# A change to a kernel

A Trainium2 kernel in raw Bass. Each change is traced through the code before it is run; then its result is given, and at the end why.

## The inputs

The reference program's inputs, by name, type and shape:

~~~text
L0_attn_x: float32 [8, 512, 128]
L0_attn_w_q: float32 [8, 8, 16]
L0_attn_w_k: float32 [8, 8, 16]
L0_attn_w_v: float32 [8, 8, 16]
L0_ffn_gate_w: float32 [128, 32]
L0_ffn_shared_gate_w: float32 [128, 256]
L0_ffn_shared_up_w: float32 [128, 256]
L0_ffn_shared_down_w: float32 [256, 128]
L0_ffn_routed_gate_w: float32 [32, 128, 256]
L0_ffn_routed_up_w: float32 [32, 128, 256]
L0_ffn_routed_down_w: float32 [32, 256, 128]
L0_c: float32 [8, 128]
L0_wmod: float32 [128, 768]
~~~

## The kernel

This version passes the check below. Parts that the changes do not touch are left out, as marked.

~~~python
from contextlib import ExitStack
import concourse.bass as bass
from concourse import mybir
F32 = mybir.dt.float32
BF16 = mybir.dt.bfloat16
I32 = mybir.dt.int32
ALU = mybir.AluOpType
ACT = mybir.ActivationFunctionType
AX = mybir.AxisListType
P = 128
D = 128
NB = 8
T = 512
TILES = T // P
HEADS = 16
HEAD_D = D // HEADS
E = 32
F = 256
FC = F // P
TOKENS = NB * T
PIECE = 32
PIECES = P // PIECE
BLOCKS = E + TOKENS // P - 1
PARTS = [0, E + 5, E + 12, BLOCKS]
BLOCKS_PER_LOAD = 8
SPARES, SPARES_FROM, SPARES_AHEAD = 5, 1, 3
RING = 24
TAILS_FROM = 8
AWAKE_BEFORE_TABLE, AWAKE_AFTER_TABLE = 6, 2
WARM_FIRST, WARM_AHEAD = 5, 2
CAP = TOKENS + P
C_BASE, C_XS, C_NUM, C_GATE = 0, D, 2 * D, 2 * D + 1
ROW = C_GATE + D
GAMMA = float(D) ** -0.5
EPS = 1e-5
FLOOR = 0.25
C_ID, C_UP, C_MASK, C_HEAD = 0, P, 2 * P, 3 * P
C_COS = 4 * P
C_SIN = C_COS + T
C_REV = C_SIN + T
C_ROW = C_REV + E
C_ALL = C_ROW + 1
class At:
    def __init__(self, k, i=None, period=4):
        self.k, self.i, self.period = k, i, period
    def __add__(self, n):
        return At(self.k + n, self.i, self.period)
    def count(self, per, extra):
        c = per * self.k + extra
        return c if self.i is None else self.i * (per * self.period) + c
    @property
    def number(self):
        return self.count(1, 0)
    def turn(self, ring, per=1, extra=0):
        c = per * (self.k // ring) + extra
        return c if self.i is None else self.i * (per * self.period // ring) + c
FIRST_STEP = -2
LAST = NB - 1
HALVED = LAST - 1
GATED = HALVED
LAYER_NORMS = {norm: n for n, norm in enumerate(
    (kind, k) for b in range(FIRST_STEP, NB + 1) for kind, k in ((0, b + 2), (1, b)) if 0 <= k < NB)}
def step_uses(b):
    return [
        ("p2", b - 1, 1), ("p3", b - 1, 2), ("s0", b - 2, 3), ("down", b - 3, 1), ("n1", b + 1, 2), ("pv", b, 1),
        ("p0", b, 0), ("q0", b + 1, 2), ("q1", b + 1, 3), ("k0", b + 1, 0), ("k1", b + 1, 1), ("s1", b - 2, 2),
        ("h2", b - 2, 3), ("p1", b, 0), ("n2", b - 1, 1), ("s2", b - 2, 2), ("s3", b - 2, 0)]
DRAIN_USES = [
    ("p2", LAST, 1), ("p3", LAST, 2), ("down", LAST - 2, 0), ("s0", LAST - 1, 3), ("h2", LAST - 1, 4), ("s1", LAST - 1, 5),
    ("s2", LAST - 1, 0), ("n2", LAST, 1), ("s3", LAST - 1, 2), ("down0", LAST - 1, 6), ("s0", LAST, 3), ("down1", LAST - 1, 5),
    ("h2", LAST, 4), ("s1", LAST, 1), ("s2", LAST, 0), ("down0", LAST, 6), ("s3", LAST, 2), ("down1", LAST, 3)]
USED_BANKS = 7
def places():
    made = [use for b in range(FIRST_STEP, NB) for use in step_uses(b) if 0 <= use[1] < NB] + DRAIN_USES
    used, place = [0] * USED_BANKS, {}
    for kind, k, bank in made:
        place[kind, k] = bank, used[bank]
        used[bank] += 1
    return place, used
PLACES, USES_OF_BANK = places()
SORT_STEPS = 3 + (E.bit_length() - 1) + 19
EXPERT_STEPS = 4
def place_of(kind, b):
    return PLACES[kind, b.k]
HALF = D // 2
PROJECTED = ("q0", "q1", "k0", "k1")
def halves(ap):
    return ap.rearrange("p (i two) -> p two i", two=2)
def block_program(nc, x, w_q, w_k, w_v, gate_w, sg_w, su_w, sd_w, rg_w, ru_w, rd_w, c, wmod, table, sel, out):
    with ExitStack() as ctx:
        def sb(name, shape, dt=F32):
            return ctx.enter_context(nc.sbuf_tensor(name, shape, dt))
        def sem(name):
            return ctx.enter_context(nc.semaphore(name))
        bank = [ctx.enter_context(nc.psum_tensor(f"bank{n}", [P, 512], F32)) for n in range(8)]
        gates = nc.dram_tensor("gates", (NB, 2 * D), F32).ap()
        sorted_rows = nc.dram_tensor("sorted_rows", ((E + 1) * CAP + P * PIECE, ROW), F32).ap()
# ... lines 98 to 100 left out
        w_v_full = sb("w_v_full", [P, D])
        w_router = sb("w_router", [P, E])
        mod_cols = sb("mod_cols", [P, 4, NB])
        ident_b = sb("ident_b", [P, P], BF16)
# ... lines 105 to 110 left out
        HALF_DOWN = E // 2 * FC * D
# ... lines 112 to 115 left out
        def carver(part):
            at = [0]
            def carve(*shape):
                n = 1
                for size in shape:
                    n *= size
                piece = part[:, at[0]:at[0] + n]
                at[0] += n
                names = "abc"[:len(shape)]
                return piece.rearrange(f"p ({' '.join(names)}) -> p {' '.join(names)}", **dict(zip(names, shape)))
            return carve
# ... lines 127 to 138 left out
        def spare_w(o, m):
            return spares[o % SPARES * (PIECES - 1) + m - 1]
# ... lines 141 to 145 left out
        normed2 = carve_late(TILES, D)
        ht2 = carve_late(2, T)
        sh_tanh = carve_late(2, T // 2)
        sh_silu = carve_late(2, T // 2)
        sh_act_t = carver(carve_late(2 * FC * T // 2))(2, FC, T // 2)
        w_qk = carve_late(2, D)
        w_sd_now = carve_late(FC * D)
        gated_sd = carver(qkt[:, 0].rearrange("p a t -> p (a t)"))(LAST + 1 - GATED, FC * D)
        last_act_t = carver(qkt[:, 1].rearrange("p a t -> p (a t)"))(2, FC * T // 2)
        stats = sb("stats", [P, 2, TILES, 6])
        mean_var = sb("mean_var", [P, NB + 1, TILES, 2])
        var_eps = sb("var_eps", [P, 2, TILES])
        rstd = sb("rstd", [P, 2, TILES])
        neg_mean = sb("neg_mean", [P, TILES])
        shift = sb("shift", [P, TILES])
        neg_max = sb("neg_max", [P, TILES])
        row_sum = sb("row_sum", [P, 2, TILES])
        row_inv = sb("row_inv", [P, TILES])
        top_logit = sb("top_logit", [P, 2, TILES])
        first = sb("first", [P, TILES])
        top_exp = sb("top_exp", [P, 2, TILES])
        half_col = sb("half_col", [P, 1])
        score = sb("score", [P, 2, TILES])
        counts = sb("counts", [P, 2, E])
        own_rank = sb("own_rank", [P, TILES, E])
        rank_own = sb("rank_own", [P, TILES])
        c_cols = sb("c_cols", [P, NB])
        c_exp = sb("c_exp", [P, NB])
        c_den = sb("c_den", [P, NB])
        c_inv = sb("c_inv", [P, NB])
        c_silu = sb("c_silu", [P, NB])
        g_over = sb("g_over", [NB, 2 * D])
        g_under = sb("g_under", [NB, 2 * D])
        g_rows = sb("g_rows", [NB, 2 * D])
        n_pad = sb("n_pad", [P, E], I32)
        n_pieces = sb("n_pieces", [P, E], I32)
        PAD = E // 2
        ends = sb("ends", [P, 2, PAD + E])
        before_me = sb("before_me", [P, E])
        blocks_before = sb("blocks_before", [P, E])
        own_before = sb("own_before", [P, 1])
# ... lines 187 to 214 left out
        w_rep = carve(3, D)
        ident = tab[:, C_ID:C_ID + P]
        cosines = tab[:, C_COS:C_SIN]
        sines = tab[:, C_SIN:C_REV]
# ... lines 219 to 239 left out
        CONSTS = 9
# ... lines 241 to 243 left out
        mod_full = sem("mod_full")
        mod_out = sem("mod_out")
        g_step = sem("g_step")
        G_STEPS = 5
        gates_kept = sem("gates_kept")
        rows_full = sem("rows_full")
        warm_made = sem("warm_made")
        rows_out_done = sem("rows_out_done")
        value_gates = sem("value_gates")
        w_made = sem("w_made")
        wv_ready = sem("wv_ready")
        stat_done = [sem("stat_done_first"), sem("stat_done_second")]
        aggr_done = [sem("aggr_done_first"), sem("aggr_done_second")]
        eps_done = sem("eps_done")
        rstd_done = sem("rstd_done")
        neg_mean_done = sem("neg_mean_done")
        shift_done = sem("shift_done")
        norm1_done = sem("norm1_done")
        norm2_done = sem("norm2_done")
        b_full = [sem(f"b_full{n}") for n in range(USED_BANKS)]
        b_out = [sem(f"b_out{n}") for n in range(USED_BANKS)]
        rot_done = sem("rot_done")
        s_full = sem("s_full")
        max_done = sem("max_done")
        exp_done = sem("exp_done")
        y_full = sem("y_full")
        inv_done = sem("inv_done")
        x2_done = sem("x2_done")
        r_full = sem("r_full")
        r_step = sem("r_step")
        top_done = sem("top_done")
# ... lines 275 to 277 left out
        rank_step = sem("rank_step")
        RANK_STEPS = 6
# ... lines 280 to 298 left out
        c_act = sem("c_act")
        c_afull = sem("c_afull")
        c_aout = sem("c_aout")
        c_dfull = sem("c_dfull")
        c_dout = sem("c_dout")
        unsorted = [sem(f"unsorted{n}") for n in range(4)]
        BANK = bank[0:USED_BANKS]
        BS = bank[4:6]
        BY = bank[6]
        BR = bank[7]
        RT = bank[0:2]
        RU = bank[2:5]
        RD = bank[5:7]
        RA = bank[7]
        logits = BR[:, 0:TILES * E].rearrange("p (j e) -> p j e", e=E)
        R0 = 256
        rank_ps = BR[:, R0:R0 + (TILES + 1) * E].rearrange("p (j e) -> p j e", e=E)
        def batches(step, between=lambda: None):
            for k in range(FIRST_STEP, NB):
                step(At(k))
                if k == -1:
                    between()
        def blocks(eng, step):
            part[:] = PARTS[0:2]
            for k in range(PARTS[0] - 3, PARTS[1] + 3):
                step(At(k))
            if eng is not nc.tensor:
                eng.wait_ge(expert_done, EXPERT_STEPS)
            used = eng.value_load(used_pieces[0:1, 0:1], min_val=0, max_val=pieces_in(BLOCKS))
            for n in range(1, len(PARTS) - 1):
                with eng.If(used > pieces_in(PARTS[n])):
                    part[:] = PARTS[n:n + 2]
                    for k in range(PARTS[n] - 3, PARTS[n + 1] + 3):
                        step(At(k))
        part = [0, 0]
        def part_start():
            return part[0]
        def part_end():
            return part[1]
        def in_part(b):
            return part[0] <= b.k < part[1]
        def in_range(b, n):
            return 0 <= b.k < n
        def overflow(b):
            return b.k - E
        def pieces_in(end):
            return PIECES * (end - E)
        def landed_rows(b):
            return sum(16 * (1 if k < E else PIECES) for k in range(b.k % RING, b.k + 1, RING))
        def row_starts(engine, rows, b, n):
            _, starts = nc.values_load_multi_w_load_instructions(
                rows[0:1, b:b + n], engines=[engine], min_val=0, max_val=(E + 1) * CAP + (P - 1) * PIECE,
                skip_runtime_bounds_check_because="DVE makes them from counts of at most TOKENS rows in E experts")
            return starts
        def down_uses(b, j):
            return f"down{j // 2}" if b.k >= HALVED else "down"
        def mean_var_of(b, n):
            return mean_var[:, NB if n else b.k]
        def layer_norm_turn(b, n):
            return LAYER_NORMS[n, b.k] + 1
        block = ctx.enter_context(nc.Block())
        def load_weight_rows(engine, m):
            for n, w in enumerate((w_q, w_k, w_v)):
                engine.dma_start(w_rep[m * HALF:(m + 1) * HALF, n],
                                 w.rearrange("q d h -> q (d h)").unsqueeze(1).broadcast_to([HEAD_D, HEADS // 2, D])
                                 ).then_inc(s_weights, 16)
        @block.sync
        def _(sp):
            sp.dma_start(c_cols[:, :], c.rearrange("b d -> d b"), allow_slow_non_contiguous=True).then_inc(s_c, 16)
            def load_x(b):
                sp.dma_start(tok[:, b, :, C_BASE:C_BASE + D], x_tok[:, b]).then_inc(s_x[b], 16)
# ... lines 370 to 384 left out
            sp.dma_start(tab[:, C_REV:], table[:, C_REV:]).then_inc(s_angles, 16)
            sp.dma_start(w_router[:, :], gate_w).then_inc(s_router, 16)
            for b in range(2, NB):
                load_x(b)
# ... lines 389 to 391 left out
            def load_up(e):
                sp.dma_start(w_gu[:, e:e + 8, 0:F], rg_w[e:e + 8].rearrange("e p n -> p e n")).then_inc(s_routed_w, 16)
                sp.dma_start(w_gu[:, e:e + 8, F:2 * F], ru_w[e:e + 8].rearrange("e p n -> p e n")).then_inc(s_routed_w, 16)
            def load_down(e):
                sp.dma_start(w_down[:, e:e + 8], rd_w[e:e + 8].rearrange("e (c p) n -> p e c n", p=P)
                             ).then_inc(s_down_w[e // 8], 16)
# ... lines 398 to 419 left out
            def room_for(b):
                if b.k >= RING:
                    o = b + -RING
                    sp.wait_ge(unsorted[o.k % 4], o.turn(4, 16, 16))
            def load_first(e):
                room_for(At(e))
                sp.dma_start(rows_in[:, e % RING], sorted_rows[(E - e) * P:(E - e + 1) * P, :]
                             ).then_inc(rows_in_s[e % RING], 16)
            def blank_tails(first, end):
                for row in row_starts(mybir.EngineType.SP, tail_row, first, end - first):
                    sp.dma_start(sorted_rows[bass.ds(row, PIECE)], sorted_rows[0:PIECE]).then_inc(tails_kept, 16)
            def load_overflow(first, end):
                sp.wait_ge(tails_kept, 16 * pieces_in(end))
                for k in range(first, end):
                    room_for(At(k))
                    for m, row in enumerate(row_starts(mybir.EngineType.SP, first_row, pieces_in(k), PIECES)):
                        sp.dma_start(rows_in[m * PIECE:(m + 1) * PIECE, k % RING], sorted_rows[bass.ds(row, PIECE), :]
                                     ).then_inc(rows_in_s[k % RING], 16)
# ... lines 438 to 445 left out
            def landed(end):
                for n in range(4):
                    sp.wait_ge(unsorted[n], 16 * len(range(n, end, 4)))
# ... lines 449 to 457 left out
        def _(pool):
# ... lines 459 to 466 left out
            def gates_joined():
                pool.wait_ge(g_step, 4)
                nc.gpsimd.tensor_tensor(g_rows[:, :], g_over[:, :], g_under[:, :], ALU.add).then_inc(g_step, 1)
            def casts():
                pool.wait_ge(s_ident, 16)
                pool.wait_ge(s_masks, 16)
                for made, column in ((ident_b, C_ID), (upper_b, C_UP), (mask_b, C_MASK)):
                    nc.gpsimd.tensor_copy(made[:, :], tab[:, column:column + P]).then_inc(consts_made, 1)
# ... lines 475 to 487 left out
            def value_weights(b):
                if b.k >= 2:
                    bk, before = place_of("pv", b + -2)
                    pool.wait_ge(b_full[bk], before + 1)
                pool.wait_ge(value_gates, b.k // (NB // 2) + 1)
                if b.k == 0:
                    pool.wait_ge(w_made, 5)
                nc.gpsimd.tensor_tensor(w_value[:, b.k % 2], w_v_full[:, :], gate_rows[:, b.k], ALU.mult
                                        ).then_inc(wv_ready, 1)
            def rotate(b, m):
                for n in (2 * m, 2 * m + 1):
                    bk, before = place_of(PROJECTED[n], b)
                    pool.wait_ge(b_out[bk], before + 1)
                if b.k >= 2:
                    pool.wait_ge(s_full, b.count(TILES, -TILES))
                nc.gpsimd.tensor_tensor(qkt[:, b.k % 2, m], rope_parts[:, 2 * m], rope_parts[:, 2 * m + 1], ALU.add
                                        ).then_inc(rot_done, 1)
            def gate_down(b, dest):
                if b.k == 0:
                    pool.wait_ge(s_shared_w, 48)
                    pool.wait_ge(rows_out_done, 16 * TILES)
                elif b.k < GATED:
                    bk, before = place_of("down", b + -1)
                    pool.wait_ge(b_full[bk], before + 1)
                nc.gpsimd.tensor_tensor(dest.rearrange("p (c n) -> p c n", c=FC), w_sd[:, :, :],
                                        tok[:, b.k, 0:1, C_GATE:C_GATE + D].broadcast_to([P, FC, D]), ALU.mult
                                        ).then_inc(sd_gated, 1)
# ... lines 515 to 556 left out
            def drain():
                last = At(LAST)
                pool.wait_ge(s_full, TILES * LAST)
                for b in range(GATED, NB):
                    gate_down(At(b), gated_sd[:, b - GATED])
                for j in range(TILES):
                    scatter(last + -3, j)
                rstd_of(last, 1)
                for b in range(LAST - 2, NB):
                    for j in range(TILES):
                        scatter(At(b), j)
# ... lines 568 to 570 left out
            def block_step(b):
                o = b + -2
                if in_part(o):
                    r = o.k % 4
                    pool.wait_ge(c_dout, o.count(1, 1))
                    nc.gpsimd.indirect_dma_start(
                        out=out_rows,
                        out_offset=bass.IndirectOffsetOnAxis(ap=rows_in[:, o.k % RING, C_NUM:C_NUM + 1].bitcast(I32), axis=0),
                        in_=rows_out[:, r], in_offset=None, bounds_check=TOKENS - 1, oob_is_err=False).then_inc(unsorted[r], 16)
            blocks(nc.gpsimd, block_step)
        @block.tensor
        def _(pe):
            def keep_warm(n):
                for _ in range(n):
                    nc.tensor.matmul(BS[1][:, 0:T // 2], normed2[:, 0], normed2[:, 0:2].rearrange("p j d -> p (j d)"), start=True, stop=True)
            pe.wait_ge(warm_made, 1)
            keep_warm(WARM_FIRST)
            pe.wait_ge(s_cond, 16)
            pe.wait_ge(c_step, 3)
            for n, part in enumerate((0, 1, 3, 4)):
                of_part = wmod_sb[:, part * D:(part + 1) * D]
                for m in range(2) if n < 2 else ():
                    nc.tensor.matmul(BR[m * HALF:(m + 1) * HALF, n * NB:(n + 1) * NB], of_part[:, m::2], c_silu[:, :],
                                     start=True, stop=True)
                if n >= 2:
                    last = nc.tensor.matmul(BR[:, n * NB:(n + 1) * NB], of_part, c_silu[:, :], start=True, stop=True)
            last.then_inc(mod_full, 1)
            def gate_columns():
                pe.wait_ge(s_cond_gates, 16)
                for n, part in enumerate((2, 5)):
                    last = nc.tensor.matmul(BY[0:NB, n * D:(n + 1) * D], c_silu[:, :], wmod_sb[:, part * D:(part + 1) * D],
                                            start=True, stop=True)
                last.then_inc(gate_full, 1)
            def bank_for(kind, b):
                bk, before = place_of(kind, b)
                if before:
                    pe.wait_ge(b_out[bk], before)
                elif bk == 6:
                    pe.wait_ge(x2_done, NB)
                elif bk >= 4:
                    pe.wait_ge(exp_done, NB * TILES)
                return BANK[bk], b_full[bk]
            def read_out(kind, b):
                bk, before = place_of(kind, b)
                pe.wait_ge(b_out[bk], before + 1)
            def normed_t(b):
                pe.wait_ge(norm1_done, b.count(1, 1))
                to, full = bank_for("n1", b)
                for j in range(TILES):
                    last = nc.tensor.transpose(to[:, j * P:(j + 1) * P], normed[:, b.k % 2, j], ident)
                last.then_inc(full, 1)
            def project(b, n):
# ... lines 623 to 628 left out
                for part in range(2):
                    cols = slice(part * T // 2, (part + 1) * T // 2)
                    for m, (to, full) in enumerate(banks):
                        rows = slice(m * HALF, (m + 1) * HALF)
                        last = nc.tensor.matmul(to[:, cols], w_qk[rows, n], ht[rows, b.k % 2, cols], start=True, stop=True)
                        if part:
                            last.then_inc(full, 1)
            def project_values(b):
                pe.wait_ge(wv_ready, b.count(1, 1))
                to, full = bank_for("pv", b)
                for j in range(TILES):
                    last = nc.tensor.matmul(to[:, j * D:(j + 1) * D], ht[:, b.k % 2, j * P:(j + 1) * P],
                                            w_value[:, b.k % 2], start=True, stop=True)
                last.then_inc(full, 1)
            def scores(b, j):
                if j == 0:
                    pe.wait_ge(rot_done, b.count(2, 2))
                if b.k > 0 or j >= 2:
                    pe.wait_ge(exp_done, b.count(TILES, j - 1))
                nc.tensor.matmul(BS[j % 2][:, 0:(j + 1) * P], qkt[:, b.k % 2, 0, j * P:(j + 1) * P],
                                 qkt[:, b.k % 2, 1, 0:(j + 1) * P], start=True, stop=True)
                nc.tensor.matmul(BS[j % 2][:, j * P:(j + 1) * P], ident_b[:, :], mask_b[:, :],
                                 start=False, stop=True, skip_group_check=True).then_inc(s_full, 1)
            def probs_turned(b, j):
                pe.wait_ge(exp_done, b.count(TILES, j + 1))
                to, full = bank_for(f"p{j}", b)
                for k in range(j + 1):
                    last = nc.tensor.transpose(to[:, k * P:(k + 1) * P], probs[:, j % 2, k * P:(k + 1) * P], ident)
                last.then_inc(full, 1)
            def values(b, j):
                read_out(f"p{j}", b)
                if j == 0:
                    bk, before = place_of("pv", b)
                    pe.wait_ge(b_out[bk], before + 1)
                if j == 0 and b.k > 0:
                    pe.wait_ge(x2_done, b.count(1, 0))
                if j == 0 and b.k == 0:
                    pe.wait_ge(value_gates, 1)
                for k in range(j + 1):
                    last = nc.tensor.matmul(BY[:, j * D:(j + 1) * D], probs_t[:, j % 2, k],
                                            values_of[:, b.k % 2, k], start=(k == 0), stop=(k == j))
                last.then_inc(y_full, 1)
            def second_t(b):
                pe.wait_ge(norm2_done, b.count(1, 1))
                to, full = bank_for("n2", b)
                for j in range(TILES):
                    last = nc.tensor.transpose(to[:, j * P:(j + 1) * P], normed2[:, j], ident)
                last.then_inc(full, 1)
            def route(b):
                if b.k == 0:
                    pe.wait_ge(s_router, 16)
                    pe.wait_ge(value_gates, 2)
                read_out("n2", b)
                if b.k > 0:
                    pe.wait_ge(rank_step, b.count(RANK_STEPS, 4 - RANK_STEPS))
                for j in range(TILES):
                    last = nc.tensor.matmul(logits[:, j], ht2[:, b.k % 2, j * P:(j + 1) * P], w_router[:, :],
                                            start=True, stop=True)
                last.then_inc(r_full, 1)
            def rows_again(b):
                to, full = bank_for("h2", b)
                for j in range(TILES):
                    last = nc.tensor.transpose(to[:, j * P:(j + 1) * P], ht2[:, b.k % 2, j * P:(j + 1) * P], ident)
                last.then_inc(full, 1)
            def rank(b):
                pe.wait_ge(onehot_done, b.count(1, 1))
                nc.tensor.matmul(rank_ps, upper_b[:, :], onehot[:, b.k], start=True, stop=True)
                for j in range(TILES):
                    last = nc.tensor.matmul(rank_ps[:, j + 1:], ones_b[:, :],
                                            onehot[:, b.k, j:j + 1].broadcast_to([P, TILES - j, E]),
                                            start=False, stop=True, skip_group_check=True)
                last.then_inc(r_full, 1)
            def shared_up(b, n):
                half, ch = n // FC, n % FC
                if b.k == 0 and n == 0:
                    pe.wait_ge(s_shared_w, 48)
                to, full = bank_for(f"s{n}", b)
                for gu in range(2):
                    last = nc.tensor.matmul(to[:, gu * T // 2:(gu + 1) * T // 2], w_sgu[:, gu, ch * P:(ch + 1) * P],
                                            ht2[:, b.k % 2, half * T // 2:(half + 1) * T // 2], start=True, stop=True)
                last.then_inc(full, 1)
            def gated_weights(b):
                return gated_sd[:, b.k - GATED] if b.k >= GATED else w_sd_now
            def shared_down(b):
                for n in range(2 * FC):
                    bk, before = place_of(f"s{n}", b)
                    pe.wait_ge(b_out[bk], before + 1)
                to, full = bank_for("down", b)
                down_of(to, b, 0, TILES, full)
            def down_of(to, b, first, end, full):
                pe.wait_ge(sd_gated, b.count(1, 1))
                w_gated = gated_weights(b)
                for j in range(first, end):
                    for ch in range(FC):
                        half = last_act_t[:, j // 2].rearrange("p (c t) -> p c t", c=FC) if b.k == LAST else sh_act_t[:, j // 2]
                        last = nc.tensor.matmul(to[:, j * D:(j + 1) * D], half[:, ch, (j % 2) * P:(j % 2 + 1) * P],
                                                w_gated[:, ch * D:(ch + 1) * D], start=(ch == 0), stop=(ch == FC - 1))
                last.then_inc(full, 1)
            def half_down(b, half):
                for ch in range(FC):
                    bk, before = place_of(f"s{half * FC + ch}", b)
                    pe.wait_ge(b_out[bk], before + 1)
                to, full = bank_for(f"down{half}", b)
                down_of(to, b, half * TILES // 2, (half + 1) * TILES // 2, full)
            def stay_awake(n):
                pe.wait_ge(x2_done, NB)
                for _ in range(n):
                    nc.tensor.matmul(BY[:, :], ident, cosines, start=True, stop=True)
            def table_rows():
                pe.wait_ge(sort_step, SORT_STEPS)
                nc.tensor.matmul(BR[0:1, 0:P], expert_col[:, :], ident, start=True, stop=True)
                nc.tensor.matmul(BR[0:1, P:2 * P], row_col[:, :], ident, start=True, stop=True)
                nc.tensor.matmul(BR[0:1, 2 * P:3 * P], tail_col[:, :], ident, start=True, stop=True).then_inc(expert_full, 1)
            def step(b):
                if in_range(b + -1, NB):
                    values(b + -1, 1)
                    probs_turned(b + -1, 2)
                if in_range(b + -2, NB):
                    route(b + -2)
                if in_range(b + -1, NB):
                    probs_turned(b + -1, 3)
                if in_range(b, NB):
                    scores(b, 0)
                if in_range(b + -1, NB):
                    values(b + -1, 2)
                    values(b + -1, 3)
                if in_range(b, NB):
                    scores(b, 1)
                if in_range(b + -2, NB):
                    shared_up(b + -2, 0)
                if in_range(b + -3, NB):
                    shared_down(b + -3)
                if in_range(b + -2, NB):
                    rank(b + -2)
                if in_range(b + 1, NB):
                    normed_t(b + 1)
                if in_range(b, NB):
                    scores(b, 2)
                    project_values(b)
# ... lines 768 to 785 left out
            def value_rows():
                pe.wait_ge(g_step, G_STEPS)
                pe.wait_ge(s_sel, 16)
                pe.wait_ge(mod_out, 2)
                for n, to in enumerate((BY, BR)):
                    for m in range(NB // 2):
                        last = nc.tensor.matmul(to[:, m * D:(m + 1) * D], sel_sb[:, n * NB // 2 + m], g_rows[:, 0:D],
                                                start=True, stop=True)
                    last.then_inc(rows_full, 1)
                keep_warm(WARM_AHEAD)
            def masks_made():
                value_rows()
                pe.wait_ge(consts_made, CONSTS)
            def drain():
                last = At(LAST)
                values(last, 1)
                probs_turned(last, 2)
                route(last + -1)
                probs_turned(last, 3)
                values(last, 2)
                values(last, 3)
                rank(last + -1)
                shared_down(last + -2)
                shared_up(last + -1, 0)
                rows_again(last + -1)
                shared_up(last + -1, 1)
                shared_up(last + -1, 2)
                second_t(last)
                shared_up(last + -1, 3)
                half_down(last + -1, 0)
                route(last)
                shared_up(last, 0)
                half_down(last + -1, 1)
                rows_again(last)
                shared_up(last, 1)
# ... lines 821 to 835 left out
            def rows_turned(b):
                pe.wait_ge(rows_in_s[b.k % RING], landed_rows(b))
                if b.k >= 2:
                    pe.wait_ge(c_tout, b.count(1, -1))
                nc.tensor.transpose(RT[b.k % 2][:, 0:P], rows_in[:, b.k % RING, C_XS:C_XS + D], ident).then_inc(c_tfull, 1)
            at = {}
            def experts_of(k):
                first, end = pieces_in(k), pieces_in(min(k + BLOCKS_PER_LOAD, part_end()))
                _, values = nc.values_load_multi_w_load_instructions(
                    expert_row[0:1, first:end:PIECES], engines=[mybir.EngineType.PE], min_val=0, max_val=(E - 1) * FC * D,
                    skip_runtime_bounds_check_because="DVE counts at most E experts and takes the minimum with E - 1")
                at.update(zip(range(first, end, PIECES), values))
            def pieces_of(b, col, width):
                expert = at[PIECES * overflow(b)]
                start = col if col < 2 * F else col - 2 * F
                first = (w_gu_flat[:, bass.ds(expert * (2 * F // (FC * D)) + start, width)] if col < 2 * F
                         else w_down_flat[:, bass.ds(expert + start, width)])
                others = [spare_w(overflow(b), m)[:, col:col + width] for m in range(1, PIECES)]
                for m, w in enumerate((first, *others)):
                    yield slice(m * PIECE, (m + 1) * PIECE), w
            def expert_up(b):
# ... lines 857 to 860 left out
                if b.k < E:
                    for n in range(2 * FC):
                        last = nc.tensor.matmul(to[:, n * P:(n + 1) * P], w_gu[:, b.k, n * P:(n + 1) * P], rows_t[:, b.k % 2],
                                                start=True, stop=True)
                    last.then_inc(c_gfull, 1)
                else:
                    pe.wait_ge(spare_made, 2 * (PIECES - 1) * (overflow(b) + 1))
                    for part_of in range(2):
                        for rows, w in pieces_of(b, part_of * F, F):
                            last = nc.tensor.matmul(to[rows, part_of * F:(part_of + 1) * F], rows_t[:, b.k % 2, rows], w,
                                                    start=True, stop=True)
                    last.then_inc(c_gfull, 1)
            def act_turned(b):
                o = overflow(b)
                pe.wait_ge(c_act, b.count(1, 1))
                if o >= 1:
                    pe.wait_ge(c_aout, o)
                for ch in range(FC):
                    last = nc.tensor.transpose(RA[:, ch * P:(ch + 1) * P],
                                               r_act[:, b.k % 2, ch * P:(ch + 1) * P], ident)
                last.then_inc(c_afull, 1)
            def expert_down(b):
# ... lines 883 to 914 left out
        def _(act):
# ... lines 916 to 918 left out
            def gates_out():
                normalise_first(At(1))
                act.wait_ge(g_step, G_STEPS)
                act.dma_start(gates, g_rows[:, :]).then_inc(gates_kept, 16)
                for n, frm in enumerate((BY, BR)):
                    act.wait_ge(rows_full, n + 1)
                    nc.scalar.copy(gate_rows[:, n * NB // 2:(n + 1) * NB // 2], frm[:, :].rearrange("p (b d) -> p b d", d=D)
                                   ).then_inc(value_gates, 1)
            def full(kind, b):
                bk, before = place_of(kind, b)
                act.wait_ge(b_full[bk], before + 1)
                return BANK[bk], b_out[bk]
            def modulated_out(b, kind, dest, n):
                frm, done = full(kind, b)
                nc.scalar.activation(dest[:, b.k % 2], frm[:, :], ACT.Identity,
                                     bias=mod_cols[:, n, b.k:b.k + 1],
                                     scale=mod_cols[:, n + 1, b.k:b.k + 1]).then_inc(done, 1)
            def exponentials(b, j):
                act.wait_ge(max_done, b.count(TILES, j + 1))
                kind, of = (f"p{j - 2}", b) if j >= 2 else (f"p{j + 2}", b + -1)
                if of.k >= 0:
                    bk, before = place_of(kind, of)
                    act.wait_ge(b_full[bk], before + 1)
                nc.scalar.activation(probs[:, j % 2, 0:(j + 1) * P], BS[j % 2][:, 0:(j + 1) * P], ACT.Exp,
                                     bias=neg_max[:, j:j + 1], scale=1.0,
                                     accum_out=row_sum[:, b.k % 2, j:j + 1]).then_inc(exp_done, 1)
            def values_out(b):
                bk, before = place_of("pv", b)
                act.wait_ge(b_full[bk], before + 1)
                if b.k >= 2:
                    act.wait_ge(y_full, b.count(TILES, -TILES))
                nc.scalar.copy(values_of[:, b.k % 2].rearrange("p j d -> p (j d)"), BANK[bk][:, :]
                               ).then_inc(b_out[bk], 1)
            def probs_out(b, j):
                frm, done = full(f"p{j}", b)
                if b.count(TILES, j - 1) > 0:
                    act.wait_ge(y_full, b.count(TILES, j - 1))
                nc.scalar.copy(probs_t[:, j % 2, 0:j + 1], frm[:, 0:(j + 1) * P].rearrange("p (k t) -> p k t", t=P)
                               ).then_inc(done, 1)
            def second_out(b):
                if b.k >= 2:
                    bk, before = place_of("s3", b + -2)
                    act.wait_ge(b_full[bk], before + 1)
                    act.wait_ge(r_full, b.count(2, -3))
                    bk, before = place_of("h2", b + -2)
                    act.wait_ge(b_full[bk], before + 1)
                modulated_out(b, "n2", ht2, 2)
            def normalise_first(b):
                act.wait_ge(shift_done, b.k)
                if b.k >= 2:
                    bk, before = place_of("n1", b + -2)
                    act.wait_ge(b_full[bk], before + 1)
                for j in range(TILES):
                    last = nc.scalar.activation(normed[:, b.k % 2, j].rearrange("p (two i) -> p i two", two=2),
                                                tok[:, b.k, j, C_BASE:C_BASE + D].rearrange("p (i two) -> p i two", two=2),
                                                ACT.Identity, bias=shift[:, j:j + 1], scale=rstd[:, 0, j:j + 1])
                last.then_inc(norm1_done, 1)
            def first_out(b):
                if b.k >= 2:
                    for kind in ("k1", "pv"):
                        bk, before = place_of(kind, b + -2)
                        act.wait_ge(b_full[bk], before + 1)
                modulated_out(b, "n1", ht, 0)
            def score_of(b):
                act.wait_ge(top_done, b.count(1, 1))
                if b.k == 0:
                    act.wait_ge(consts_made, CONSTS)
                nc.scalar.activation(top_exp[:, b.k % 2], top_logit[:, b.k % 2], ACT.Tanh, scale=0.5).then_inc(sig_tanh, 1)
                act.wait_ge(sig_tanh, b.count(1, 1))
                nc.scalar.activation(score[:, b.k % 2], top_exp[:, b.k % 2], ACT.Identity, bias=half_col[:, :], scale=0.5
                                     ).then_inc(score_done, 1)
            def scaled_out(b):
                frm, done = full("h2", b)
                act.wait_ge(score_done, b.count(1, 1))
                for j in range(TILES):
                    last = nc.scalar.activation(tok[:, b.k, j, C_XS:C_XS + D], frm[:, j * P:(j + 1) * P], ACT.Copy,
                                                scale=score[:, b.k % 2, j:j + 1])
                last.then_inc(done, 1)
            def shared_tanh(b, n):
                bk, before = place_of(f"s{n}", b)
                act.wait_ge(b_full[bk], before + 1)
                if b.k > 0 or n >= 2:
                    of, out_before = place_of(f"s{(n + 2) % 4}", b if n >= 2 else b + -1)
                    act.wait_ge(b_out[of], out_before + 1)
                if b.k == LAST:
                    nc.scalar.activation(sh_silu[:, n % 2], BANK[bk][:, 0:T // 2], ACT.Silu).then_inc(tanh_done, 1)
                    return
                nc.scalar.activation(sh_tanh[:, n % 2], BANK[bk][:, 0:T // 2], ACT.Tanh, scale=0.5).then_inc(tanh_done, 1)
            def step(b):
                if in_range(b + -1, NB):
                    exponentials(b + -1, 2)
                if in_range(b + -3, NB):
                    scaled_out(b + -3)
                if in_range(b + -1, NB):
                    probs_out(b + -1, 1)
                if in_range(b + -2, NB):
                    second_out(b + -2)
                if in_range(b + -3, NB):
                    shared_tanh(b + -3, 2)
                    shared_tanh(b + -3, 3)
                if in_range(b + -1, NB):
                    exponentials(b + -1, 3)
                    probs_out(b + -1, 2)
                    probs_out(b + -1, 3)
                if in_range(b, NB):
                    exponentials(b, 0)
                if b.k > 0 and in_range(b + 1, NB):
                    normalise_first(b + 1)
                if in_range(b + -2, NB):
                    shared_tanh(b + -2, 0)
                if in_range(b + 1, NB):
                    first_out(b + 1)
                if in_range(b, NB):
                    values_out(b)
                    probs_out(b, 0)
                    exponentials(b, 1)
                if in_range(b + -2, NB):
                    shared_tanh(b + -2, 1)
                    score_of(b + -2)
            def drain():
                last = At(LAST)
                exponentials(last, 2)
                scaled_out(last + -2)
                probs_out(last, 1)
                second_out(last + -1)
                shared_tanh(last + -2, 2)
                shared_tanh(last + -2, 3)
                exponentials(last, 3)
                probs_out(last, 2)
                probs_out(last, 3)
                shared_tanh(last + -1, 0)
                score_of(last + -1)
                shared_tanh(last + -1, 1)
                shared_tanh(last + -1, 2)
                second_out(last)
                shared_tanh(last + -1, 3)
                scaled_out(last + -1)
                score_of(last)
                nc.scalar.activation(c_exp[:, :], c_cols[:, :], ACT.Silu)
                shared_tanh(last, 0)
                shared_tanh(last, 1)
                scaled_out(last)
                shared_tanh(last, 2)
                shared_tanh(last, 3)
            act.wait_ge(mod_out, 2)
# ... lines 1064 to 1066 left out
            def experts_of_pieces(o):
                if o == 0:
                    act.wait_ge(expert_done, EXPERT_STEPS)
                    act.wait_ge(s_routed_w, 16 * 2 * E // 8)
                    for landed in s_down_w:
                        act.wait_ge(landed, 16)
                _, experts = nc.values_load_multi_w_load_instructions(
                    expert_row[0:1, PIECES * o + 1:PIECES * (o + 1)], engines=[mybir.EngineType.Activation],
                    min_val=0, max_val=(E - 1) * FC * D,
                    skip_runtime_bounds_check_because="DVE counts at most E experts and takes the minimum with E - 1")
                at.update(((o, m + 1), value) for m, value in enumerate(experts))
            def copy_up(o, m):
                nc.scalar.copy(spare_w(o, m)[:, 0:2 * F], w_gu_flat[:, bass.ds(at[o, m] * (2 * F // (FC * D)), 2 * F)]
                               ).then_inc(spare_made, 1)
            def copy_down(o, m):
                nc.scalar.copy(spare_w(o, m)[:, 2 * F:], w_down_flat[:, bass.ds(at[o, m], FC * D)]).then_inc(spare_made, 1)
            def copies(b):
                if b.k < E:
# ... lines 1085 to 1096 left out
            def copies_for(o):
                if SPARES <= o < overflow(At(part[1])):
                    experts_of_pieces(o)
                    act.wait_ge(c_dfull, E + o - SPARES + 1)
                    for m in range(1, PIECES):
                        copy_up(o, m)
                        copy_down(o, m)
            def block_step(b):
# ... lines 1105 to 1108 left out
                if in_part(n):
                    act.wait_ge(c_tfull, n.count(1, 1))
                    if n.k >= 2:
                        act.wait_ge(c_gfull, n.count(1, -1))
                    nc.scalar.copy(rows_t[:, n.k % 2], RT[n.k % 2][:, 0:P]).then_inc(c_tout, 1)
                if in_part(b):
                    act.wait_ge(c_gfull, b.count(1, 1))
# ... lines 1116 to 1120 left out
                if in_part(o) and o.k >= E:
                    act.wait_ge(c_afull, overflow(o) + 1)
                    act.wait_ge(c_dfull, o.count(1, -2))
                    nc.scalar.copy(r_act_t[:, o.k % 3], RA[:, 0:F].rearrange("p (c t) -> p c t", c=FC)).then_inc(c_aout, 1)
            blocks(nc.scalar, block_step)
        @block.vector
        def _(dve):
            V = nc.vector
# ... lines 1129 to 1158 left out
            dve.wait_ge(mod_full, 1)
            cols = BR[:, 0:4 * NB].rearrange("p (a two b) -> p a two b", two=2, b=NB)
            kept = mod_cols[:, :, :].rearrange("p (a two) b -> p a two b", two=2)
            V.tensor_copy(kept[:, :, 0], cols[:, :, 0]).then_inc(mod_out, 1)
            V.tensor_scalar(kept[:, :, 1], cols[:, :, 1], 1.0, None, ALU.add).then_inc(mod_out, 1)
            def weights_made():
                dve.wait_ge(s_weights, 16 * 6)
                dve.wait_ge(s_head, 16)
                head = tab[:, C_HEAD:C_HEAD + D]
                for n, scale in ((0, GAMMA), (1, 1.0)):
                    for m in range(2):
                        rows = slice(m * HALF, (m + 1) * HALF)
                        V.scalar_tensor_tensor(out=w_qk[rows, n].rearrange("p (twice i) -> p twice i", twice=2),
                                               in0=halves(w_rep[rows, n])[:, m:m + 1].broadcast_to([HALF, 2, HALF]), scalar=scale,
                                               in1=halves(head[rows])[:, m:m + 1].broadcast_to([HALF, 2, HALF]),
                                               op0=ALU.mult, op1=ALU.mult).then_inc(w_made, 1)
                V.tensor_tensor(w_v_full[:, :], w_rep[:, 2], head, ALU.mult).then_inc(w_made, 1)
            def gates_made():
                dve.wait_ge(gate_full, 1)
                g = BY[0:NB, 0:2 * D]
                V.tensor_scalar(g_over[:, :], g, FLOOR, None, ALU.max).then_inc(g_step, 1)
                V.tensor_scalar(g_under[:, :], g, -FLOOR, None, ALU.min).then_inc(g_step, 1)
                dve.wait_ge(g_step, 1)
                V.scalar_tensor_tensor(out=g_over[:, :], in0=g, scalar=0.0, in1=g_over[:, :], op0=ALU.is_ge, op1=ALU.mult
                                       ).then_inc(g_step, 1)
                dve.wait_ge(g_step, 2)
                V.scalar_tensor_tensor(out=g_under[:, :], in0=g, scalar=0.0, in1=g_under[:, :], op0=ALU.is_lt, op1=ALU.mult
                                       ).then_inc(g_step, 1)
            def weights_and_gates():
                weights_made()
                gates_made()
# ... lines 1190 to 1204 left out
            def rope_part(b, n):
                if b.k == 0 and n == 0:
                    dve.wait_ge(s_angles, 16 * 4)
                bk, before = place_of(PROJECTED[n], b)
                dve.wait_ge(b_full[bk], before + 1)
                if b.k > 0:
                    dve.wait_ge(rot_done, b.count(2, n // 2 - 1))
                V.tensor_tensor(rope_parts[:, n], BANK[bk][:, :], sines if n % 2 else cosines, ALU.mult
                                ).then_inc(b_out[bk], 1)
            def row_max(b, j):
                dve.wait_ge(s_full, b.count(TILES, j + 1))
                if b.k > 0:
                    dve.wait_ge(exp_done, b.count(TILES, j + 1 - TILES))
                V.tensor_reduce(neg_max[:, j:j + 1], BS[j % 2][:, 0:(j + 1) * P], AX.X, ALU.max, negate=True
                                ).then_inc(max_done, 1)
            def attention_out(b):
                dve.wait_ge(y_full, b.count(TILES, TILES))
                V.reciprocal(row_inv[:, :], row_sum[:, b.k % 2]).then_inc(inv_done, 1)
                dve.wait_ge(inv_done, b.count(1, 1))
                for j in range(TILES):
                    last = V.scalar_tensor_tensor(out=tok[:, b.k, j, C_BASE:C_BASE + D], in0=BY[:, j * D:(j + 1) * D],
                                                  scalar=row_inv[:, j:j + 1], in1=tok[:, b.k, j, C_BASE:C_BASE + D],
                                                  op0=ALU.mult, op1=ALU.add)
                last.then_inc(x2_done, 1)
            def choose(b):
                dve.wait_ge(r_full, b.count(2, 1))
                V.tensor_reduce(top_logit[:, b.k % 2], logits, AX.X, ALU.max).then_inc(top_done, 1)
                dve.wait_ge(top_done, b.count(1, 1))
                V.tensor_tensor(logits, logits, top_logit[:, b.k % 2].unsqueeze(2).broadcast_to([P, TILES, E]),
# ... lines 1234 to 1237 left out
                dve.wait_ge(r_step, b.count(3, 2))
                V.tensor_reduce(first[:, :], logits, AX.X, ALU.max).then_inc(r_step, 1)
                dve.wait_ge(r_step, b.count(3, 3))
                V.tensor_tensor(onehot[:, b.k, 0:TILES], logits, first[:, :].unsqueeze(2).broadcast_to([P, TILES, E]),
                                ALU.is_equal).then_inc(onehot_done, 1)
            def ranks_out(b):
                dve.wait_ge(r_full, b.count(2, 2))
                V.tensor_tensor(rank_ps, rank_ps, counts[:, (b.k + 1) % 2].unsqueeze(1).broadcast_to([P, TILES + 1, E]),
                                ALU.add).then_inc(rank_step, 1)
# ... lines 1247 to 1275 left out
            def gated_out(b, kind, first, end):
                bk, before = place_of(kind, b)
                dve.wait_ge(b_full[bk], before + 1)
                base = tok[:, b.k, first:end, C_BASE:C_BASE + D]
                shared = BANK[bk][:, first * D:end * D].rearrange("p (j d) -> p j d", d=D)
                V.tensor_tensor(base, base, shared, ALU.add).then_inc(b_out[bk], 1)
# ... lines 1282 to 1321 left out
            def chained(ins):
                steps[0] += 1
                ins.then_inc(sort_step, 1)
                dve.wait_ge(sort_step, steps[0])
# ... lines 1326 to 1363 left out
            def tables_out():
                dve.wait_ge(expert_full, 1)
                V.tensor_scalar(expert_row[:, :], BR[0:1, 0:P], float(E - 1), float(FC * D), ALU.min, ALU.mult
                                ).then_inc(expert_done, 1)
                V.tensor_copy(first_row[:, :], BR[0:1, P:2 * P]).then_inc(expert_done, 1)
                V.tensor_copy(tail_row[:, :], BR[0:1, 2 * P:3 * P]).then_inc(expert_done, 1)
            def drain():
                last = At(LAST)
# ... lines 1372 to 1426 left out
_INS = ["L0_attn_x", "L0_attn_w_q", "L0_attn_w_k", "L0_attn_w_v", "L0_ffn_gate_w", "L0_ffn_shared_gate_w",
# ... lines 1428 to 1449 left out
def kernel(**inputs):
# ... lines 1451 to 1457 left out
    for name, a in [(n, _np.ascontiguousarray(inputs[n])) for n in _INS] + [("table", table), ("sel", sel)]:
        arrays[f"in_{name}"] = a
        args.append(nc.dram_tensor(f"in_{name}", a.shape, _mybir.dt.from_np(a.dtype), kind="ExternalInput").ap())
    args.append(nc.dram_tensor("out_0", (NB, T, D), F32, kind="ExternalOutput").ap())
# ... lines 1462 to 1465 left out
~~~

## The check

Each version is built for the chip and then run in the instruction-level simulator with its race detector on. The run must end, and the outputs must be finite and agree with the reference within bounds. A version can fail by a data race, a semaphore race, a deadlock, NaN or inf, wrong values, a read of memory that it has not written, or a refusal by the build. The simulator fills memory that was never written with NaN and refuses most reads of bytes that still belong to an earlier tile.

## Change 1, to the kernel above

~~~diff
--- before.py
+++ after.py
@@ -168,6 +168,7 @@
         score = sb("score", [P, 2, TILES])
         counts = sb("counts", [P, 2, E])
         own_rank = sb("own_rank", [P, TILES, E])
+        logits_t = sb("logits_t", [P, P])
         rank_own = sb("rank_own", [P, TILES])
         c_cols = sb("c_cols", [P, NB])
         c_exp = sb("c_exp", [P, NB])
@@ -256,6 +257,8 @@
         aggr_done = [sem("aggr_done_first"), sem("aggr_done_second")]
         eps_done = sem("eps_done")
         rstd_done = sem("rstd_done")
+        e_full = sem("e_full")
+        e_out = sem("e_out")
         neg_mean_done = sem("neg_mean_done")
         shift_done = sem("shift_done")
         norm1_done = sem("norm1_done")
@@ -311,6 +314,7 @@
         RD = bank[5:7]
         RA = bank[7]
         logits = BR[:, 0:TILES * E].rearrange("p (j e) -> p j e", e=E)
+        by_expert = BR[:, TILES * E:TILES * E + P]
         R0 = 256
         rank_ps = BR[:, R0:R0 + (TILES + 1) * E].rearrange("p (j e) -> p j e", e=E)
         def batches(step, between=lambda: None):
@@ -679,12 +683,26 @@
                     pe.wait_ge(s_router, 16)
                     pe.wait_ge(value_gates, 2)
                 read_out("n2", b)
+                if b.k == LAST:
+                    logits_free(b)
+                    for j in range(TILES):
+                        last = nc.tensor.matmul(logits[:, j], ht2[:, b.k % 2, j * P:(j + 1) * P], w_router[:, :],
+                                                start=True, stop=True)
+                    last.then_inc(r_full, 1)
+                    return
+                if b.k > 0:
+                    pe.wait_ge(e_out, b.k)
+                for j in range(TILES):
+                    last = nc.tensor.matmul(by_expert[j * E:(j + 1) * E], w_router[:, :], ht2[:, b.k % 2, j * P:(j + 1) * P],
+                                            start=True, stop=True)
+                last.then_inc(e_full, 1)
+            def logits_free(b):
                 if b.k > 0:
                     pe.wait_ge(rank_step, b.count(RANK_STEPS, 4 - RANK_STEPS))
-                for j in range(TILES):
-                    last = nc.tensor.matmul(logits[:, j], ht2[:, b.k % 2, j * P:(j + 1) * P], w_router[:, :],
-                                            start=True, stop=True)
-                last.then_inc(r_full, 1)
+            def logits_turned(b):
+                pe.wait_ge(e_out, b.k + 1)
+                logits_free(b)
+                nc.tensor.transpose(BR[:, 0:TILES * E], logits_t[:, :], ident).then_inc(r_full, 1)
             def rows_again(b):
                 to, full = bank_for("h2", b)
                 for j in range(TILES):
@@ -749,6 +767,8 @@
                     probs_turned(b + -1, 3)
                 if in_range(b, NB):
                     scores(b, 0)
+                if in_range(b + -2, NB):
+                    logits_turned(b + -2)
                 if in_range(b + -1, NB):
                     values(b + -1, 2)
                     values(b + -1, 3)
@@ -802,6 +822,7 @@
                 probs_turned(last, 2)
                 route(last + -1)
                 probs_turned(last, 3)
+                logits_turned(last + -1)
                 values(last, 2)
                 values(last, 3)
                 rank(last + -1)
@@ -973,6 +994,11 @@
                                                 tok[:, b.k, j, C_BASE:C_BASE + D].rearrange("p (i two) -> p i two", two=2),
                                                 ACT.Identity, bias=shift[:, j:j + 1], scale=rstd[:, 0, j:j + 1])
                 last.then_inc(norm1_done, 1)
+            def logits_out(b):
+                act.wait_ge(e_full, b.k + 1)
+                if b.k > 0:
+                    act.wait_ge(r_full, b.count(2, -1))
+                nc.scalar.copy(logits_t[:, :], by_expert).then_inc(e_out, 1)
             def first_out(b):
                 if b.k >= 2:
                     for kind in ("k1", "pv"):
@@ -1019,6 +1045,9 @@
                 if in_range(b + -1, NB):
                     exponentials(b + -1, 3)
                     probs_out(b + -1, 2)
+                if in_range(b + -2, NB):
+                    logits_out(b + -2)
+                if in_range(b + -1, NB):
                     probs_out(b + -1, 3)
                 if in_range(b, NB):
                     exponentials(b, 0)
@@ -1045,6 +1074,7 @@
                 shared_tanh(last + -2, 3)
                 exponentials(last, 3)
                 probs_out(last, 2)
+                logits_out(last + -1)
                 probs_out(last, 3)
                 shared_tanh(last + -1, 0)
                 score_of(last + -1)
~~~

### Trace

**1. Hunks in order.**
- `logits_t`: new SBUF tensor [128, 128] F32, 512 bytes per partition.
- `e_full`, `e_out`: two new semaphores.
- `by_expert = BR[:, TILES * E:TILES * E + P]`: bank 7, columns 128 to 255.
- `route`: for b < LAST, four matmuls into `by_expert`, then `e_full`. For LAST the old path stays. The `rank_step` wait moves to `logits_free`.
- `logits_turned`: waits `e_out` and `rank_step`, transposes into `BR[:, 0:128]`, increments `r_full`.
- PE step: `logits_turned(b-2)` after `scores(b, 0)`. PE drain: `logits_turned(6)` after `probs_turned(7, 3)`.
- ACT: `logits_out` copies `by_expert` to `logits_t`, placed between `probs_out(b-1, 2)` and `probs_out(b-1, 3)`, and in the drain for batch 6.

**2. Columns and operand legality.** TILES*E = 128, so logits hold columns 0 to 127, `by_expert` 128 to 255, and `rank_ps` 256 to 415. Nothing overlaps and all of it fits in 512 columns. The new matmul has stationary `w_router[128, 32]` and moving `ht2[128, 128]`, so its output is [32, 128]. Output partitions start at 0, 32, 64, 96, which the Trainium skill's tensor engine page names as the legal column-tile starts. The ACT copy reads PSUM as F32 and writes F32 SBUF, with 128 partitions on both sides. The transpose takes F32 `logits_t` and F32 `ident` into an F32 bank. All legal.

**3. Does the layout come back right?** Partition j*32+e, column t of `by_expert` is the sum over d of w_router[d, e] * ht2[d, j*128+t]. The transpose puts it in row t, column j*32+e. `logits` is `"p (j e) -> p j e"`, so it lands at logits[t, j, e], the old value. LAST writes the same place directly. No value fault.

**4. Who writes `logits_t` before its read?** `by_expert` is covered by four 32-row matmuls for all 128 partitions, and the last carries `e_full`. The tensor engine completes matmuls in program order, so one increment covers the four. `logits_out` waits `e_full >= b.k + 1` and fills all of `logits_t`; `logits_turned` waits `e_out >= b.k + 1`. For b=0: 1 and 1; b=3: 4 and 4; b=6: 7 and 7. No unwritten read.

**5. Reuse.** `route(b)` waits `e_out >= b`: for b=1 that is the copy of batch 0 done, for b=6 it is 6. `logits_out(b)` waits `r_full >= 2b - 1`. `r_full` runs logits 0 = 1, rank 0 = 2, logits 1 = 3, so 2b-1 is `logits_turned(b-1)`: 1 for b=1, 11 for b=6. So `logits_t` is not overwritten before its transpose. Closed.

**6. Does `r_full` keep its order?** In a PE step `logits_turned(b-2)` precedes `rank(b-2)`. In the drain `logits_turned(6)` precedes `rank(6)`. `choose` waits 2b+1 and `ranks_out` 2b+2, unchanged. `second_out(b)` waits 2b-3, the logits of b-2; these now come after the matmuls that read `ht2`, so the wait is stronger. Each new semaphore has one incrementing engine.

**7. Trip counts.** Step runs to b=7, so both new functions see batches 0 to 5 there and 6 in each drain. Batch 7 returns early from `route`, with neither `logits_out` nor `logits_turned`. Seven increments of each meet seven uses.

**8. Written bits.** Does `start=True` in `route` harm an open group? The PSUM page says it clears bits over the bank and the written quadrants, not data. The only accumulating group in this bank is `rank(b)`, whose matmuls are consecutive on PE and begin with their own `start=True`. Closed.

**9. PE and ACT in a circle?** At PE step 4: `route(2)`, `probs_turned(3, 3)`, `scores(4, 0)`, `logits_turned(2)`. ACT reaches `logits_out(2)` after `exponentials(3, 3)` and `probs_out(3, 2)`. The latter needs p2 of batch 3, which PE made before `route(2)`, and `y_full >= 13`, met by `values(3, 0)`; its call is in omitted lines, ahead of this step's `values(3, 1)`. PE's `values(3, 2)` needs `probs_out(3, 2)`, before `logits_out` on ACT; `values(3, 3)` needs `probs_out(3, 3)`, after it, and PE issues that after `logits_turned(2)`. No circle between these two.

**10. DVE in the circle?** `exponentials(3, 3)` needs `row_max(3, 3)`. If DVE queued `choose(2)` ahead of it, `choose` would wait for `logits_turned(2)`, which now follows that exponential: a deadlock. The old order allowed either. DVE's `step` is left out. ACT's step needs the row max in its first half and `score_of(b-2)` only at its end, which fits `row_max` first but does not prove it. This stays open.

**11. Bank 7 against DVE.** `route(b)` no longer waits `rank_step`; could it write the bank while `ranks_out(b-1)` works there? The skill says a TensorE write and a VectorE access in one bank and quadrant collide even at other columns. Take `route(2)`, PE step 4. Before it PE ran `probs_turned(3, 2)`, which waits `exp_done` of (3, 2), and that exponential waits `max_done` from DVE's `row_max(3, 2)`. `read_out("n2", 2)` adds the chain from batch 2's norm. `rank(1)` was issued in PE step 3 before `scores(3, 2)`. Thus if DVE's `ranks_out(1)` precedes `row_max(3, 2)` in its stream, the bank access is ordered behind it, given in-order execution on DVE. The DVE `step` is left out, so the placement is not shown; PE order favours it.

**12. ACT's read of bank 7.** Between `e_full` and `e_out` PE writes only other banks: p3 in bank 2 and `BS[0]`, bank 4. `choose(b)` cannot start until `logits_turned(b)`. `ranks_out(b-1)` rests on step 11's chain, as `logits_out` follows `route`. At b=0, `value_gates >= 2` puts ACT's earlier read of BR before the write.

**13. Space.** 512 bytes is small growth, and the total cannot be formed with the carving lines left out.

**14. Weighing.** No printed line gives a certain fault. Values, counts, reuse and operands close. Two possibilities hang on the unseen DVE order: a deadlock if `choose` precedes `row_max(b, 3)`, and a bank 7 race if `ranks_out` trails the next `row_max(b, 2)`. The riskiest access is the `by_expert` write without `rank_step`, which `pe.wait_ge(exp_done, b.count(TILES, j + 1))` in `probs_turned` closes under the likely DVE order. The forecast is a pass, with the race and then the deadlock as remaining risks.

Verdict before the run: it passes the check (chance of passing: 64 in 100).

### Result

The version failed with a data race.

~~~text
PsumBankConflict: PSUM bank conflict (core 0): PE WRITE(bank7) and the earlier DVE READ(bank7) both use PSUM bank 7, partitions 0-31, and nothing orders them: the earlier instruction is DVE instruction #156 and engine PE is only synchronized with DVE instructions through #152.
Prior Instruction I-8349 : DVE TensorTensor out=[dt.float32@own_rank_set:[[128, 128], [1, 128]]] in=[dt.float32@bank7_set+256:[[512, 128], [1, 128]], dt.bfloat16@onehot_set:[[1280, 128], [1, 128]]] op=AluOpType.mult  update:S[rank_step]++1
Current Instruction I-2924 :  PE Matmult wait:S[e_out]>=1 out=[dt.float32@bank7_set+128:[[512, 32], [1, 128]]] in=[dt.float32@late_set+3072:[[6144, 128], [1, 128]], dt.float32@w_router_set:[[32, 128], [1, 32]]] start_tensor_calc=True stop_tensor_calc=True tile_size=(128, 32) tile_position=(0, 0) 
~~~

## Trying a fix

Step 11 found this. PE's `by_expert` matmul in `route(1)`, waiting only `e_out` >= 1, meets DVE #156, the `own_rank` multiply reading `rank_ps`; PE is synchronized through #152. The moved `rank_step` wait set it off and must again precede every `route` write.

~~~diff
--- before.py
+++ after.py
@@ -684,6 +684,6 @@
                     pe.wait_ge(value_gates, 2)
                 read_out("n2", b)
+                logits_free(b)
                 if b.k == LAST:
-                    logits_free(b)
                     for j in range(TILES):
                         last = nc.tensor.matmul(logits[:, j], ht2[:, b.k % 2, j * P:(j + 1) * P], w_router[:, :],
~~~

`route(1)` now waits `rank_step` >= 4 and `route(6)` >= 34, the counts and place of the passing kernel, so the DVE accesses of the previous batch precede both the matmuls and ACT's later copy. The second wait in `logits_turned` is already met. No space or count changes. The remaining risk is step 10's: a left-out DVE order with `choose` ahead of `row_max(b, 3)` would deadlock. The likely order avoids it. Chance of passing: 80 in 100.

The patched version passed the check.

The run confirms that the restored `rank_step` wait removes the conflict and that no deadlock follows; the patched version was not run on a chip. That the fourth `rank_step` count of a batch covers DVE's last access to bank 7 rests on left-out lines and on the run. The patch cures the fault, giving up overlap of the `by_expert` matmuls with the previous batch's DVE work on bank 7. The wait in `logits_turned` is now redundant. "waiting only `e_out` >= 1" is false: `route(1)` also waits through `read_out("n2", b)`. "every `route` write" excludes batch 0.

## Why change 1 failed

Access to PSUM needs order per bank and quadrant, so disjoint columns do not separate a PE write from a DVE read. Before the change, `route` waited on `rank_step` directly before its first write to `BR` for every batch after the first, which kept that write behind the previous batch's DVE read.

A chip would be exposed too: the Trainium skill's PSUM page says a TensorE write overlapping a VectorE read in one bank and quadrant raises `PSUM_COLLISION`, even at disjoint columns, and corrupts reads. Whether the two overlap in time was not run.

The trace in hindsight. Step 11 asked the right question, left it conditional and leaned the wrong way: "PE order favours it". It took as likely that DVE runs `ranks_out(b - 1)` before `row_max(b + 1, 2)`. Issuing `rank` before `scores(b, 2)` on PE fixes the order of PE's work, not where DVE queues its consumers. The message shows that the chain did not order the read: PE had passed the chain from `row_max(2, 2)`, yet it was ordered only through #152, ahead of the multiply at #156.

The printed code was enough not to lean that way. In the old `route` the `rank_step` wait stood directly before the first write to `BR`; the diff puts four writes to the same bank ahead of it, and no printed wait left ahead of those writes counts `rank_step`.

Step 12 leaned on step 11, and step 14 named `probs_turned`'s `exp_done` wait as the closing line, which it is not. The deadlock left open in step 10 does not occur in the patched version, which keeps the `logits_turned` placement and ran to its end.

To carry over. When a change adds a PSUM write ahead of a wait that used to guard the bank, keep that wait before the first write to any column of the bank in the same quadrants, unless another wait, direct or through other engines, orders the write after the other engine's last access. The order in which PE issues producers does not show how DVE orders their consumers.
